# A change to a kernel

A Trainium2 kernel in Tile for eight cores. Each change is traced through the code before it is run; then its result is given, and at the end why.

## The inputs

From the reference program:

~~~python
kernel_name = 'mk_prb_d1_jaxref_r4_40b166'
_drawn_inputs = setup_float32
def setup_float32(seed: int=0):
    np.random.seed(seed)
    _w = jnp.asarray
    def _L0_attn_setup():
        import jax, jax.numpy as jnp
        import numpy as np
        import math
        FACTOR = 1
        key = jax.random.key(0)
        x = jax.random.normal(key, (8, 128, 1024), dtype=jnp.float32)
        return {'x': x}
    _L0_attn_in = _L0_attn_setup()
    def _L0_ffn_setup():
        import jax, jax.numpy as jnp
        import numpy as np
        _TRIPLES = [(1, 2, 3), (1, 4, 5), (1, 7, 6), (2, 4, 6), (2, 5, 7), (3, 4, 7), (3, 6, 5)]
        def _oct_struct():
            S = np.zeros((8, 8, 8), np.float32)
            S[0, 0, 0] = 1.0
            for i in range(1, 8):
                S[0, i, i] = 1.0
                S[i, 0, i] = 1.0
                S[i, i, 0] = -1.0
            for a, b, c in _TRIPLES:
                for x, y, z in ((a, b, c), (b, c, a), (c, a, b)):
                    S[x, y, z] = 1.0
                    S[y, x, z] = -1.0
            return jnp.asarray(S)
        S_OCT = _oct_struct()
        N_EMBD = 1024
        HIDDEN = 2732
        def ternary_dequant(W):
            scale = jnp.mean(jnp.abs(W))
            Wq = scale * jnp.clip(jnp.round(W / scale), -1.0, 1.0)
            return W + jax.lax.stop_gradient(Wq - W)
        def oct_ternary_linear(xp, W):
            Wq = ternary_dequant(W)
            M = jnp.einsum('jik,jod->koid', S_OCT, Wq)
            return jnp.einsum('...id,koid->...ko', xp, M)
        key = jax.random.key(0)
        k1, k2, k3, k4 = jax.random.split(key, 4)
        B, T = (2, 512)
        d8, h8 = (N_EMBD // 8, HIDDEN // 8)
        std_in = 1.0 / np.sqrt(N_EMBD)
        std_h = 1.0 / np.sqrt(HIDDEN)
        return {'x': jax.random.normal(k1, (B, T, N_EMBD), jnp.float32), 'w_gate': jax.random.normal(k2, (8, h8, d8), jnp.float32) * std_in, 'w_up': jax.random.normal(k3, (8, h8, d8), jnp.float32) * std_in, 'w_down': jax.random.normal(k4, (8, d8, h8), jnp.float32) * std_h}
    _L0_ffn_in = _L0_ffn_setup()
    _d = {'L0_attn_x': _L0_attn_in['x'], 'L0_ffn_w_gate': _L0_ffn_in['w_gate'], 'L0_ffn_w_up': _L0_ffn_in['w_up'], 'L0_ffn_w_down': _L0_ffn_in['w_down']}
    _x0 = _d['L0_attn_x']
    _d['L0_attn_x'] = jax.random.normal(jax.random.fold_in(jax.random.key(0), 1), (1, 2048, 1024), dtype=_x0.dtype)
    del _x0
    return _d
def setup_float32(seed=0):
    import zlib
    import numpy as np
    out = dict(_drawn_inputs(seed))
    spreads = {}
    factors = {}
    for name, (base, spread) in spreads.items():
        noise = np.random.default_rng([zlib.crc32(name.encode()), seed]).standard_normal(out[name].shape)
        drawn = base * np.exp(spread * noise) if base else spread * noise
        out[name] = jnp.asarray(drawn.astype(out[name].dtype))
    for name, factor in factors.items():
        out[name] = (out[name] * factor).astype(out[name].dtype)
    return out
def setup_inputs():
    return {k: jnp.asarray(v).astype(jnp.bfloat16) for k, v in setup_float32(0).items()}
~~~

## The kernel

This version passes the check below.

~~~python
import itertools
from contextlib import ExitStack
import numpy as np
import ml_dtypes
from concourse import mybir, bass
from concourse.masks import make_identity
from concourse.libnrt import PhysicalAddress, get_dma_mask_from_physical
from concourse.kernels.custom_comms.subchip_allgather import logical_to_physical_core_id
A = mybir.AluOpType
F = mybir.ActivationFunctionType
BF = mybir.dt.bfloat16
F32 = mybir.dt.float32
U32 = mybir.dt.uint32
L = 1024
H8 = 341
CH = ((0, 128), (128, 128), (256, 85))
NW = 8 * H8 * 128
WARM = (9, 3)
def input_shard_spec():
    eight = ("core_a", "core_b", "hbm")
    return {
        "L0_attn_x": (None, eight, None),
        "L0_ffn_w_gate": (eight, None, None),
        "L0_ffn_w_up": (eight, None, None),
        "L0_ffn_w_down": (None, eight, None),
    }
def _oct_signs():
    sg = np.zeros((8, 8), int)
    sg[0, 0] = 1
    for i in range(1, 8):
        sg[0, i] = sg[i, 0] = 1
        sg[i, i] = -1
    for a, b, c in ((1, 2, 3), (1, 4, 5), (1, 7, 6), (2, 4, 6), (2, 5, 7), (3, 4, 7), (3, 6, 5)):
        for x, y in ((a, b), (b, c), (c, a)):
            sg[x, y] = 1
            sg[y, x] = -1
    return sg
SG = _oct_signs()
def _chi(c, i):
    return -1 if bin(c & i).count("1") & 1 else 1
def _blocks(xv, wv, av):
    flip = lambda v, i: -1 if v and i == 3 else 1
    found = {}
    for A, B, a, e in itertools.product(range(2), range(2), range(4), range(4)):
        bad = []
        for k, i in itertools.product(range(4), range(4)):
            sg = SG[(4 * A + k) ^ (4 * B + i), 4 * B + i]
            if sg != _chi(e, k) * flip(av[A], k) * _chi(a, i) * flip(xv[A, B], i) * flip(wv[A, B], k ^ i):
                bad.append((k, i, sg))
        if len(bad) == 4:
            found.setdefault((A, B), (a, e, bad))
    assert len(found) == 4, sorted(found)
    return found
AB = [(A, B) for A in range(2) for B in range(2)]
GXV, GWV, GAV = {(A, B): 1 - (A ^ B) for A, B in AB}, {k: 1 for k in AB}, (0, 0)
GBLK = _blocks(GXV, GWV, GAV)
DXV, DWV, DAV = {(A, B): 1 - B for A, B in AB}, {(A, B): 1 - A for A, B in AB}, (0, 1)
DBLK = _blocks(DXV, DWV, DAV)
def _tables():
    n = np.arange(512)[:, None] - 511.5
    k = np.arange(1, 513)[None, :]
    ca = np.cos(2 * np.pi * k * n / L)
    cb = np.sin(2 * np.pi * k * n / L)
    kk = np.arange(1, 513)[:, None]
    t = np.arange(1, 513)[None, :]
    ck = np.where(kk == 512, 1.0, 2.0) / L
    cc = -ck * (1.0 - np.cos(2 * np.pi * ((kk * t) % L) / L))
    b = lambda m: np.ascontiguousarray(m.reshape(4, 128, 512).transpose(1, 0, 2)).astype(ml_dtypes.bfloat16)
    return b(ca), b(cb), b(cc)
def kernel(tc, ins, outs):
    nc = tc.nc
    V, S, G, P = nc.vector, nc.scalar, nc.gpsimd, nc.tensor
    x = ins["L0_attn_x"]
    out = outs[0]
    ta, tb, tcc = _tables()
    ta, tb, tcc = (nc.inline_tensor(m, name=nm) for m, nm in ((ta, "dct"), (tb, "dst"), (tcc, "corr")))
    GROUP = [list(range(8))]
    PIECES = [(0, 0, 512), (0, 512, 1024), (1, 0, 512), (1, 512, 768), (1, 768, 1024)]
    with (
        tc.sbuf_pool(name="sb", bufs=1) as pool,
        tc.sbuf_pool(name="wk", bufs=2) as wk,
        tc.psum_pool(name="ps", bufs=1) as ps,
        tc.tile_pool(name="dr", bufs=1, space=bass.MemoryType.DRAM) as dpool,
        ExitStack() as ctx,
    ):
        def bank(i, shape, dtype=F32):
            return ps.tile(shape, dtype, name=f"bank{i}", tag=f"bank{i}")
        def behind(a, b, sync=True):
            a, b = (getattr(i, "ins", i) for i in (a, b))
            cls = mybir.DependencyClass.Sync if sync else mybir.DependencyClass.NoSync
            tc.add_manual_dep(a, b.name, mybir.DependencyInfo(cls, mybir.DependencyReason.DATA), reason="leaves the DMA engines or the engine to the exchange")
        sums = pool.tile([128, 8, 8], F32, name="sums")
        WR = [pool.tile([128, 8, 2 * sz], BF, name=f"wr{c}") for c, (_, sz) in enumerate(CH)]
        DR = pool.tile([128, 8, 4 * 384], BF, name="DR")
        every = [pool.tile([128, 7, c1 - c0], BF, name=f"every{i}") for i, (_, c0, c1) in enumerate(PIECES)]
        cc = ctx.enter_context(tc.collective(replica_groups=GROUP, shared_outs=[sums[:], *[w[:] for w in WR], DR[:], *[e[:] for e in every]], sems=5 + len(PIECES)))
        ident = pool.tile([128, 128], BF, name="ident")
        make_identity(nc, ident[:])
        ones = pool.tile([128, 128], F32, name="ones")
        V.memset(ones[:], 1.0)
        pre = pool.tile([128, 1], F32, name="pre")
        mhalf = pool.tile([128, 1], F32, name="mhalf")
        G.memset(mhalf[:], -0.5)
        rb = pool.tile([128, 2], F32, name="rb")
        G.iota(rb[:], [[128 * 2048, 2]], base=0, channel_multiplier=2048, allow_small_or_imprecise_dtypes=True)
        euler = pool.tile([128, 2, 3], F32, name="euler")
        G.memset(euler[:], float(np.e))
        m192 = pool.tile([128, 1], F32, name="m192")
        V.memset(m192[:], -192.0)
        warm = pool.tile([128, 512], BF, name="warm")
        V.memset(warm[:], 0.0)
        asum = pool.tile([128, 8], F32, name="asum")
        V.memset(asum[:], 0.0)
        SD = pool.tile([128, 4, 3, 8, 16], BF, name="SD")
        tern = pool.tile([128, 3, 2, 4, 16], BF, name="tern")
        half = pool.tile([128, 3, 2, 4, 16], BF, name="half")
        V.memset(SD[64:128, 0:4:3, 2], 0.0)
        V.memset(tern[64:128, 2], 0.0)
        rawm = pool.tile([128, 2, 2, 128], BF, name="rawm")
        rawt = pool.tile([128, 2, 128], BF, name="rawt")
        rawd = pool.tile([128, H8], BF, name="rawd")
        wg, wu = (ins["L0_ffn_" + nm] for nm in ("w_gate", "w_up"))
        main = lambda w: w[0, 0:256, :].rearrange("(c p) d -> p c d", p=128)
        xs = pool.tile([128, 2, 1024], BF, name="xs")
        for t in range(2):
            nc.sync.dma_start(out=xs[:, t], in_=x[0, t * 128:(t + 1) * 128, :])
        nc.scalar.dma_start(out=rawm[:, 1], in_=main(wu))
        nc.scalar.dma_start(out=rawm[:, 0], in_=main(wg))
        nc.sync.dma_start(out=rawd[:], in_=ins["L0_ffn_w_down"].rearrange("j o d -> (j o) d"))
        for m, w in enumerate((wg, wu)):
            nc.sync.dma_start(out=rawt[:85, m], in_=w[0, 256:H8, :])
        CA = pool.tile([128, 4, 512], BF, name="CA", tag="tCA")
        CB = pool.tile([128, 4, 512], BF, name="CB", tag="tCB")
        CC = pool.tile([128, 4, 512], BF, name="CC")
        nc.sync.dma_start(out=CA[:], in_=ta[:])
        late = [nc.sync.dma_start(out=CB[:], in_=tb[:])]
        tot = pool.tile([128, 4], F32, name="tot")
        scale = pool.tile([128, 4], F32, name="scale")
        inv = pool.tile([128, 3], F32, name="inv")
        sud = pool.tile([128, 1], F32, name="sud")
        sud2 = pool.tile([128, 2], F32, name="sud2")
        SW = [pool.tile([128, 2, sz], BF, name=f"sw{c}") for c, (_, sz) in enumerate(CH)]
        st = pool.tile([128, 2, 2, 6], F32, name="st")
        mv = pool.tile([128, 2, 2], F32, name="mv")
        ve = pool.tile([128, 2], F32, name="ve")
        rstd = pool.tile([128, 2], F32, name="rstd")
        xn = pool.tile([128, 2, 1024], BF, name="xn")
        xx = dpool.tile([256, 2, 1024], BF, name="xx")
        early = pool.tile([128, 3, 2048], BF, name="early", tag="early")
        fold = early[:, 0].rearrange("p (e t f) -> p e t f", e=2, t=2)
        fT = early[:, 1].rearrange("p (e c f) -> p e c f", e=2, c=4)
        xu = early[:, 2].rearrange("p (h i f) -> p h i f", h=2, i=4)
        X2 = pool.tile([128, 2, 8, 256], BF, name="X2")
        XH = pool.tile([128, 2, 8, 256], BF, name="XH")
        AX = mybir.AxisListType
        E = mybir.EngineType
        def quantise(aps, eng):
            for ap, m in aps:
                eng.tensor_scalar(ap, ap, inv[:ap.shape[0], m:m + 1], 192.0, A.mult, A.add)
            for ap, m in aps:
                eng.tensor_scalar(ap, ap, 191.0, 193.0, A.max, A.min)
        def spread(c):
            sz = CH[c][1]
            b = bank(1 + c, [128, 2, 128], BF)
            for m in range(2):
                P.transpose(b[:, m, :sz], rawm[:, m, c] if c < 2 else rawt[:sz, m], ident[:sz, :sz])
            return S.activation(SW[c][:], b[:, :, :sz], F.Identity, bias=m192[:])
        def send(c):
            inc = cc.remote_dma_broadcast_einops(WR[c][:], SW[c][:].rearrange("p m o -> p (m o)"), remote_sem=cc.sems[1 + c], repeat="R p f -> S p R f")
            cc.wait_inc(cc.sems[1 + c], inc, acquire=[WR[c][:]])
        def xh(A_, eng):
            for B in range(2):
                v = GXV[A_, B]
                for z in range(2):
                    op = eng.tensor_tensor(XH[:, v, 4 * B + z:4 * B + 4:2], xu[:, B, 0::2], xu[:, B, 3::-2] if v else xu[:, B, 1::2], A.subtract if z else A.add)
            return op
        WH = [pool.tile([128, 8, 2 * sz], BF, name=f"wh{c}") for c, (_, sz) in enumerate(CH)]
        wu_ = {}
        def hadamard(c, eng, level, zs=(0, 1)):
            f = 2 * CH[c][1]
            if level == 0 and zs[0] == 0:
                wu_[c] = pool.tile([128, 2, 4, f], BF, name=f"wu{c}", tag=("wu0", "tCA", "tCB")[c])
            u = wu_[c]
            w = WR[c][:].rearrange("p (h j) f -> p h j f", h=2)
            o = WH[c][:].rearrange("p (h j) f -> p h j f", h=2)
            for z in zs:
                if level == 0:
                    eng.tensor_tensor(u[:, :, 2 * z:2 * z + 2], w[:, :, 0:2], w[:, :, 2:4], A.subtract if z else A.add)
                else:
                    eng.tensor_tensor(o[:, :, z::2], u[:, :, 0::2], u[:, :, 3::-2], A.subtract if z else A.add)
        hT = pool.tile([128, 8, 3, 256], BF, name="hT")
        HH = pool.tile([128, 8, 3, 256], BF, name="HH", tag="early")
        STEPS = [(ch, A_, 0, 256) for ch in range(2) for A_ in range(2)] + [(2, A_, t0, 128) for t0 in (0, 128) for A_ in range(2)]
        KBANK = [(2, 3, 0, 2), (3, 0, 2, 3), (0, 1, 2, 3), (0, 1, 2, 3)] + [(0, 1)] * 4
        CBANK = [(5, 6, 7, 4)] * 4 + [(5, 6), (7, 4)] * 2
        gk, gv, had, sil, up, hu = ({} for _ in range(6))
        small = []
        def tick():
            for f in small.pop(0) if small else ():
                f()
        def corrections(n):
            ch, A_, t0, w = STEPS[n]
            sz, g = CH[ch][1], 512 // w
            banks = iter(CBANK[n])
            for m in range(2):
                for q in range(4 // g):
                    b = had[n, m, q] = bank(next(banks), [128, g, w])
                    i = 0
                    for z in range(g):
                        for B in range(2):
                            for kc, ic, sg in GBLK[A_, B][2]:
                                if kc == g * q + z:
                                    j = (4 * A_ + kc) ^ (4 * B + ic)
                                    P.matmul(b[:sz, z], lhsT=WR[ch][:, j, m * sz:(m + 1) * sz], rhs=X2[:, 0 if sg > 0 else 1, 4 * B + ic, t0:t0 + w], start=i == 0, stop=False, skip_group_check=True)
                                    i += 1
        def scratch(name, shape, w, **kw):
            t = wk.tile([128, int(np.prod(shape)) * 256], BF, name=name, **kw)[:, :int(np.prod(shape)) * w]
            return t.rearrange("p (m c t) -> p m c t", m=shape[0], c=4) if len(shape) == 2 else t.rearrange("p (c t) -> p c t", c=4)
        def products(n, ms=(0, 1)):
            ch, A_, t0, w = STEPS[n]
            sz, g = CH[ch][1], 512 // w
            if ms[0] == 0:
                gk[n] = scratch("gk", (2, 4), w)
            for m in ms:
                for q in range(4 // g):
                    b = bank(KBANK[n][m * (4 // g) + q], [128, g, w])
                    for z in range(g):
                        c = g * q + z
                        for B in range(2):
                            a, e, _ = GBLK[A_, B]
                            P.matmul(b[:sz, z], lhsT=WH[ch][:, 4 * (A_ ^ B) + (c ^ e), m * sz:(m + 1) * sz], rhs=XH[:, GXV[A_, B], 4 * B + (c ^ e ^ a), t0:t0 + w], start=B == 0, stop=B == 1)
                    S.mul(gk[n][:sz, m, g * q:g * q + g], b[:sz], 0.125)
        def combine(n, parts=(slice(0, 2),)):
            ch, A_, t0, w = STEPS[n]
            sz = CH[ch][1]
            gu = scratch("gu", (2, 4), w, bufs=1)
            gv[n] = scratch("gv", (2, 4), w)
            for ms in parts:
                for z in range(2):
                    tick()
                    V.tensor_tensor(gu[:sz, ms, 2 * z:2 * z + 2], gk[n][:sz, ms, 0:2], gk[n][:sz, ms, 2:4], A.subtract if z else A.add)
                for z in range(2):
                    tick()
                    V.tensor_tensor(gv[n][:sz, ms, z::2], gu[:sz, ms, 0::2], gu[:sz, ms, 1::2], A.subtract if z else A.add)
        def inject(n, ms=(0, 1)):
            ch, A_, t0, w = STEPS[n]
            sz, g = CH[ch][1], 512 // w
            if ms[0] == 0:
                sil[n] = scratch("sil", (4,), w)
                up[n] = scratch("up", (4,), w)
            for m in ms:
                for q in range(4 // g):
                    b = had[n, m, q]
                    ks = slice(g * q, g * q + g)
                    P.matmul(b[:sz], lhsT=ident[:sz, :sz], rhs=gv[n][:sz, m, ks], start=False, stop=True, skip_group_check=True)
                    if m == 0:
                        S.activation(sil[n][:sz, ks], b[:sz], F.Silu, scale=scale[:sz, 0:1])
                    else:
                        S.copy(up[n][:sz, ks], b[:sz])
        def multiply(n):
            ch, A_, t0, w = STEPS[n]
            sz, g = CH[ch][1], 512 // w
            ht = hT[:sz, 4 * A_:4 * A_ + 4, ch, t0:t0 + w]
            for q in range(4 // g):
                ks = slice(g * q, g * q + g)
                tick()
                V.tensor_tensor(ht[:, ks], sil[n][:sz, ks], up[n][:sz, ks], A.mult)
            hu[n] = scratch("hu", (4,), w, bufs=3)
            for z in range(2):
                tick()
                V.tensor_tensor(hu[n][:sz, 2 * z:2 * z + 2], ht[:, 0:2], ht[:, 2:4], A.subtract if z else A.add)
        def hidden(n, eng):
            ch, A_, t0, w = STEPS[n]
            sz = CH[ch][1]
            for z in range(2):
                eng.tensor_tensor(HH[:sz, 4 * A_ + z:4 * A_ + 4:2, ch, t0:t0 + w], hu[n][:sz, 0::2], hu[n][:sz, 3::-2] if DXV[0, A_] else hu[n][:sz, 1::2], A.subtract if z else A.add)
        order = ctx.enter_context(ExitStack())
        order.enter_context(tc.manual_schedule(engines={E.DVE, E.Activation, E.Pool, E.PE}))
        S.activation(pre[:], ones[:, 0:1], F.Silu)
        wb = bank(3, [128, 512])
        def idle(n):
            for _ in range(n):
                P.matmul(wb[:], lhsT=warm[:, :128], rhs=warm[:], start=True, stop=True)
        idle(WARM[0])
        nm = pool.tile([128, 2], F32, name="nm")
        ssq = pool.tile([128, 2], F32, name="ssq")
        junk = pool.tile([128, 256], BF, name="junk")
        for h in range(2):
            V.bn_stats(st[:, 0, h], xs[:, 0, h * 512:(h + 1) * 512])
        V.bn_aggr(mv[:, 0], st[:, 0])
        S.activation(xn[:, 1], xs[:, 1], F.Identity, scale=-1.0 / L, accum_out=nm[:, 1:2])
        S.activation(junk[:].rearrange("p (c d) -> p c d", c=2), rawm[:, 0], F.Abs, accum_out=asum[:, 0:1])
        S.activation(xn[:, 1], xs[:, 1], F.Square, bias=nm[:, 1:2], accum_out=ssq[:, 1:2])
        V.tensor_reduce(asum[:, 2:3], rawm[:, 1], AX.XY, A.add, apply_absolute_value=True)
        V.tensor_reduce(asum[:, 4:5], rawd[:], AX.X, A.add, apply_absolute_value=True)
        last = V.tensor_reduce(asum[:85, 1:4:2], rawt[:85], AX.X, A.add, apply_absolute_value=True)
        for d in late:
            behind(d, last)
        G.tensor_scalar(ve[:, 0:1], mv[:, 0, 1:2], 1e-5, None, A.add)
        G.tensor_tensor(rstd[:, 0:1], ve[:, 0:1], mhalf[:], A.pow)
        inc = cc.remote_dma_broadcast_einops(sums[:], asum[:], remote_sem=cc.sems[0], repeat="R p f -> S p R f")
        cc.wait_inc(cc.sems[0], inc, acquire=[sums[:]])
        G.tensor_scalar(ve[:, 1:2], ssq[:, 1:2], 1.0 / L, 1e-5, A.mult, A.add)
        G.tensor_tensor(rstd[:, 1:2], ve[:, 1:2], mhalf[:], A.pow)
        fb = [bank(4 + e, [128, 4, 256], BF) for e in range(2)]
        xb = [bank(6 + h, [128, 4, 256], BF) for h in range(2)]
        tk = [slice(t * 128, (t + 1) * 128) for t in range(2)]
        def norm(t):
            V.tensor_scalar(xn[:, t], xs[:, t], nm[:, t:t + 1] if t else mv[:, 0, 0:1], rstd[:, t:t + 1], A.add if t else A.subtract, A.mult)
        def foldup(t, e):
            V.tensor_tensor(fold[:, e, t], xn[:, t, 0:512], xn[:, t, 1023:511:-1], A.subtract if e else A.add)
        def rows(t):
            for c in range(8):
                P.transpose(xb[c // 4][:, c % 4, tk[t]], xn[:, t, c * 128:(c + 1) * 128], ident[:])
        def folds(t, e):
            for c in range(4):
                P.transpose(fb[e][:, c, tk[t]], fold[:, e, t, c * 128:(c + 1) * 128], ident[:])
        norm(0)
        rows(0)
        for e in range(2):
            foldup(0, e)
            folds(0, e)
        idle(WARM[1])
        norm(1)
        b = bank(0, [128, 64])
        P.matmul(b[:], lhsT=ones[:], rhs=sums[:].rearrange("p r c -> p (r c)"), start=True, stop=True)
        V.tensor_reduce(tot[:], b[:].rearrange("p (r c z) -> p c r z", c=4, z=2), AX.XY, A.add)
        rows(1)
        foldup(1, 0)
        folds(1, 0)
        V.tensor_scalar(scale[:], tot[:], 1.0 / NW, None, A.mult)
        foldup(1, 1)
        folds(1, 1)
        V.reciprocal(inv[:], scale[:, 0:3])
        quantise([(rawm[:, m], m) for m in range(2)], V)
        for c2 in range(2):
            S.copy(fT[:, 0, 2 * c2:2 * c2 + 2], fb[0][:, 2 * c2:2 * c2 + 2])
        spread(0)
        spread(1)
        send(0)
        send(1)
        quantise([(rawt[:85, m], m) for m in range(2)], G)
        quantise([(rawd[:], 2)], G)
        for c2 in range(2):
            S.copy(fT[:, 1, 2 * c2:2 * c2 + 2], fb[1][:, 2 * c2:2 * c2 + 2])
        for q in range(2):
            V.tensor_scalar(X2[:, 0, 4 * q:4 * q + 4], xb[q][:], 2.0, None, A.mult)
        xv_ = X2[:, 0].rearrange("p (h i) t -> p h i t", h=2)
        for z in range(2):
            h2 = V.tensor_tensor(xu[:, :, 2 * z:2 * z + 2], xv_[:, :, 0:2], xv_[:, :, 2:4], A.subtract if z else A.add)
        xh(0, V)
        V.tensor_tensor(sud[:], scale[:, 1:2], scale[:, 2:3], A.mult)
        V.tensor_scalar(sud2[:, 0:1], sud[:], 2.0, None, A.mult)
        V.tensor_scalar(sud2[:, 1:2], sud[:], 0.25, None, A.mult)
        PT = pool.tile([128, 4, 256], BF, name="PT")
        db = [bank(kc, [128, 2, 256]) if kc < 3 else None for kc in range(4)]
        def dft(e, c2, kc):
            for c in (2 * c2, 2 * c2 + 1):
                P.matmul(db[kc][:, e], lhsT=(CA, CB)[e][:, c, kc * 128:(kc + 1) * 128], rhs=fT[:, e, c], start=e == 0 and c == 0, stop=c == 3, skip_group_check=True)
        for c2 in range(2):
            for kc in range(3):
                dft(0, c2, kc)
        sw2 = spread(2)
        send(2)
        behind(nc.sync.dma_start(out=CC[:], in_=tcc[:]), sw2)
        for t in range(2):
            behind(nc.sync.dma_start(out=xx[t * 128:(t + 1) * 128], in_=xn[:, t].unsqueeze(1).to_broadcast([128, 2, 1024])), h2)
        xh(1, G)
        for q in range(2):
            S.mul(X2[:, 1, 4 * q:4 * q + 4], xb[q][:], -2.0)
        for c2 in range(2):
            for kc in range(3):
                dft(1, c2, kc)
        db[3] = bank(3, [128, 2, 256])
        for e in range(2):
            for c2 in range(2):
                dft(e, c2, 3)
        hadamard(0, V, 0)
        for kc in range(4):
            sq = wk.tile([128, 2, 256], BF, name="sq")
            S.activation(sq[:], db[kc][:], F.Square)
            V.tensor_tensor(PT[:, kc], sq[:, 0], sq[:, 1], A.add)
        hadamard(0, V, 1)
        corrections(0)
        b = bank(3, [128, 3, 128], BF)
        for c, (d0, sz) in enumerate(CH):
            P.transpose(b[:sz, c], rawd[:, d0:d0 + sz], ident[:])
        for cs, sz in ((slice(0, 2), 128), (slice(2, 3), 85)):
            S.activation(tern[:sz, cs].rearrange("p c h j o -> p c (h j o)"), b[:sz, cs], F.Identity, bias=m192[:sz])
            S.mul(SD[:sz, 0, cs].rearrange("p c j o -> p c (j o)"), tern[:sz, cs].rearrange("p c h j o -> p c (h j o)"), sud2[:sz, 0:1])
        v8 = pool.tile([128, 2, 8], F32, name="v8")
        i8 = pool.tile([128, 2, 8], U32, name="i8")
        cb = [bank(t, [128, 512]) for t in range(2)]
        for t in range(2):
            for kc in range(4):
                P.matmul(cb[t][:], lhsT=PT[:, kc, tk[t]], rhs=CC[:, kc], start=kc == 0, stop=kc == 3)
        def largest(t):
            V.max(v8[:, t], cb[t][:])
            V.max_index(i8[:, t], v8[:, t], cb[t][:])
        largest(0)
        hadamard(1, G, 0)
        for cs, sz in ((slice(0, 2), 128), (slice(2, 3), 85)):
            V.tensor_scalar(SD[:sz, 3, cs].rearrange("p c j o -> p c (j o)"), SD[:sz, 0, cs].rearrange("p c j o -> p c (j o)"), -1.0, None, A.mult)
        ch_ = lambda ap: ap.rearrange("p c h j o -> p (c h) (j o)")
        for z in range(2):
            V.tensor_tensor(ch_(half[:, :, :, 2 * z:2 * z + 2]), ch_(tern[:, :, :, 0:2]), ch_(tern[:, :, :, 2:4]), A.subtract if z else A.add)
        for wv in range(2):
            for z in range(2):
                dst = SD[:, 1 + wv].rearrange("p c (h j) o -> p (c h) j o", h=2)[:, :, z::2]
                hv = half[:].rearrange("p c h j o -> p (c h) j o")
                V.tensor_tensor(dst, hv[:, :, 0::2], hv[:, :, 3::-2] if wv else hv[:, :, 1::2], A.subtract if z else A.add)
        inc = cc.remote_dma_broadcast_einops(DR[:], SD[:].rearrange("p v c j o -> p (v c j o)"), remote_sem=cc.sems[4], repeat="R p f -> S p R f")
        cc.wait_inc(cc.sems[4], inc, acquire=[DR[:]])
        DV = DR[:].rearrange("p r (v c j o) -> p v c j r o", v=4, c=3, j=8)
        def step(n):
            for m in range(2):
                products(n + 1, (m,))
                inject(n, (m,))
            combine(n + 1)
            multiply(n)
            corrections(n + 1)
        products(0)
        combine(0, (slice(0, 1), slice(1, 2)))
        largest(1)
        products(1)
        combine(1)
        inject(0)
        hadamard(1, G, 1)
        hadamard(2, G, 0)
        hadamard(2, G, 1)
        DV = DR[:].rearrange("p r (v c j o) -> p v c j r o", v=4, c=3, j=8)
        def step(n):
            for m in range(2):
                products(n + 1, (m,))
                inject(n, (m,))
            combine(n + 1)
        tf = pool.tile([128, 2, 3], F32, name="tf")
        msk = pool.tile([128, 2, 3], F32, name="msk")
        n12 = pool.tile([128, 2, 1], F32, name="n12")
        off = pool.tile([128, 2, 2, 3], U32, name="off")
        mir = pool.tile([128, 2, 3], F32, name="mir")
        wt = pool.tile([128, 2, 4], F32, name="wt")
        ws = pool.tile([128, 2], F32, name="ws")
        bc = pool.tile([128, 2, 2], F32, name="bc")
        offset = lambda t, z: V.tensor_scalar(off[:, t, z], (mir if z else tf)[:, t], rb[:, t:t + 1], None, A.add)
        small += [
            [lambda: V.tensor_scalar(tf[:], i8[:, :, 0:3], 1.0, None, A.add)],
            [lambda: V.tensor_scalar(msk[:], tf[:], 512.0, None, A.not_equal), lambda: V.tensor_scalar(mir[:], tf[:], -2.0, 1024.0, A.mult, A.add)],
            [lambda: V.tensor_tensor(n12[:], msk[:, :, 0:1], msk[:, :, 1:2], A.mult), lambda: offset(0, 0)],
            [lambda: V.tensor_scalar(msk[:, :, 2:3], n12[:], -1.0, 1.0, A.mult, A.add), lambda: offset(1, 0)],
            [lambda: V.tensor_tensor(mir[:], mir[:], msk[:], A.mult)],
            [lambda: V.tensor_tensor(mir[:], mir[:], tf[:], A.add)],
            [lambda: offset(0, 1), lambda: offset(1, 1)],
        ]
        multiply(0)
        corrections(1)
        hidden(0, G)
        step(1)
        while small:
            tick()
        G.memset(wt[:, :, 0], 1.0)
        G.tensor_tensor(wt[:, :, 1:4], euler[:], v8[:, :, 0:3], A.pow)
        gat = pool.tile([128, 2, 3, 1024], BF, name="gat")
        xflat = xx[:].flatten().unsqueeze(1)
        def gather(t, z):
            for s in range(3):
                G.indirect_dma_start(out=gat[:, t, s], out_offset=None, in_=xflat, in_offset=bass.IndirectOffsetOnAxis(ap=off[:, t, z, s:s + 1], axis=0),
                                     **(dict(compute_op=A.add) if z else {}))
        gather(0, 0)
        gather(1, 0)
        weight = lambda t: V.tensor_scalar(wt[:, t], wt[:, t], ws[:, t:t + 1], None, A.mult)
        small += [
            [lambda: V.tensor_scalar(msk[:], msk[:], 0.5, 0.5, A.mult, A.add), lambda: V.tensor_scalar(nm[:, 0:1], mv[:, 0, 0:1], -1.0, None, A.mult)],
            [lambda: V.tensor_tensor(wt[:, :, 1:4], wt[:, :, 1:4], msk[:], A.mult)],
            [lambda: V.tensor_reduce(ws[:], wt[:, :, 1:4], AX.X, A.add)],
            [lambda: V.tensor_scalar(ws[:], ws[:], 2.0, 1.0, A.mult, A.add)],
            [lambda: V.reciprocal(ws[:], ws[:])],
            [lambda: weight(0), lambda: weight(1)],
            [lambda: V.tensor_tensor(bc[:, 0], wt[:, :, 0], rstd[:], A.mult)],
            [lambda: V.tensor_tensor(bc[:, 1], bc[:, 0], nm[:], A.mult), lambda: V.tensor_scalar(bc[:, 0], bc[:, 0], 1.0, None, A.add)],
        ]
        multiply(1)
        corrections(2)
        hidden(1, G)
        gather(0, 1)
        gather(1, 1)
        step(2)
        while small:
            tick()
        dg = pool.tile([128, 2, 3, 128], BF, name="dg")
        base = xn
        def diagonals(t):
            for k in range(3):
                S.mul(dg[:, t, k], ident[:], wt[:, t, 1 + k:2 + k])
        def own(t):
            S.activation(base[:, t], xs[:, t], F.Identity, bias=bc[:, 1, t:t + 1], scale=bc[:, 0, t:t + 1])
        ot = xs
        kb, pb, vs = {}, {}, {}
        def down(t, A_, chs, i=None):
            if chs[0] == 0:
                kb[t, A_] = bank(i, [128, 4, 128])
            b = kb[t, A_]
            for ch in chs:
                sz = CH[ch][1]
                for c in range(4):
                    for B in range(2):
                        a, e, _ = DBLK[A_, B]
                        P.matmul(b[:, c], lhsT=HH[:sz, 4 * B + (c ^ e ^ a), ch, tk[t]], rhs=DV[:sz, 1 + DWV[A_, B], ch, 4 * (A_ ^ B) + (c ^ e)],
                                 start=ch == 0 and c == 0 and B == 0, stop=ch == 2, skip_group_check=True)
        def spreadout(t, A_):
            kk = wk.tile([128, 4, 128], BF, name="kk")
            S.activation(kk[:], kb[t, A_][:], F.Copy, scale=sud2[:, 1:2])
            u = wk.tile([128, 4, 128], BF, name="u")
            v = vs[t, A_] = wk.tile([128, 4, 128], BF, name="v")
            for z in range(2):
                V.tensor_tensor(u[:, 2 * z:2 * z + 2], kk[:, 0:2], kk[:, 2:4], A.subtract if z else A.add)
            V.tensor_tensor(v[:, 0::2], u[:, 0::2], u[:, 1::2], A.add)
            if DAV[A_]:
                V.tensor_tensor(v[:, 1], u[:, 0], u[:, 1], A.subtract)
                V.tensor_tensor(v[:, 3], u[:, 3], u[:, 2], A.subtract)
            else:
                V.tensor_tensor(v[:, 1::2], u[:, 0::2], u[:, 1::2], A.subtract)
            V.tensor_tensor(v[:].rearrange("p k o -> p (k o)"), v[:].rearrange("p k o -> p (k o)"), base[:, t, 512 * A_:512 * A_ + 512], A.add)
        def piece(i, chs, at=None):
            t, c0, c1 = PIECES[i]
            A_ = c0 // 512
            if chs[0] == 0:
                pb[i] = bank(at, [128, (c1 - c0) // 128, 128])
            b = pb[i]
            n = 0
            for ch in chs:
                sz = CH[ch][1]
                if ch == 2:
                    for k in range(3):
                        P.matmul(b[:], lhsT=dg[:, t, k], rhs=gat[:, t, k, c0:c1], start=False, stop=False, skip_group_check=True)
                for k8 in range(c0 // 128, c1 // 128):
                    for B in range(2):
                        for kc, ic, sg in DBLK[A_, B][2]:
                            if kc == k8 - 4 * A_:
                                P.matmul(b[:, k8 - c0 // 128], lhsT=hT[:sz, 4 * B + ic, ch, tk[t]], rhs=DV[:sz, 0 if sg > 0 else 3, ch, k8 ^ (4 * B + ic)],
                                         start=ch == 0 and n == 0, stop=ch == 2, skip_group_check=True)
                                n += 1
            if chs[-1] == 2:
                V.tensor_tensor(ot[:, t, c0:c1].rearrange("p (k o) -> p k o", o=128), b[:], vs[t, A_][:, c0 // 128 - 4 * A_:c1 // 128 - 4 * A_], A.add)
        multiply(2)
        corrections(3)
        hidden(2, V)
        step(3)
        multiply(3)
        corrections(4)
        diagonals(0)
        hidden(3, V)
        down(0, 0, (0,), 2)
        step(4)
        multiply(4)
        hidden(4, V)
        own(0)
        corrections(5)
        down(0, 0, (1,))
        piece(0, (0,), 3)
        products(6)
        inject(5)
        multiply(5)
        hidden(5, V)
        combine(6)
        piece(0, (1,))
        corrections(6)
        diagonals(1)
        down(0, 0, (2,))
        spreadout(0, 0)
        piece(0, (2,))
        products(7)
        down(0, 1, (0, 1, 2), 2)
        inject(6)
        combine(7)
        multiply(6)
        hidden(6, V)
        own(1)
        spreadout(0, 1)
        piece(1, (0, 1, 2), 3)
        corrections(7)
        inject(7)
        multiply(7)
        hidden(7, V)
        down(1, 0, (0, 1), 0)
        piece(2, (0, 1), 5)
        down(1, 1, (0, 1), 1)
        down(1, 0, (2,))
        spreadout(1, 0)
        piece(2, (2,))
        down(1, 1, (2,))
        spreadout(1, 1)
        for i in range(3, len(PIECES)):
            piece(i, (0, 1, 2), 3 + i)
        order.close()
        orow = out[0].rearrange("(r t p) d -> p r t d", t=2, p=128)
        stores = "out"
        def store(q, ap, src):
            ins_ = q.dma_start(out=ap, in_=src)
            ins_ = getattr(ins_, "ins", ins_)
            tc.declare_no_dep(ins_, group=stores, reason="the stores write disjoint parts of the output")
            tc.add_to_no_dep_group(stores, ins_)
        for t, c0, c1 in PIECES:
            store(nc.scalar, orow[:, 0, t, c0:c1], ot[:, t, c0:c1])
        for arm in tc.SwitchCoreId([E.Pool, E.SP], n=128):
            r = arm.logical % 8
            phys = [logical_to_physical_core_id(arm.logical - r + q, arm.node_id_4, trn_type="TRN2") for q in range(8)]
            masks = [get_dma_mask_from_physical(phys[q], phys[0]) for q in range(8)]
            pa = PhysicalAddress.from_phys(phys[0])
            for i, (t, c0, c1) in enumerate(PIECES):
                sem = cc.sems[5 + i]
                if r == 0:
                    cc.wait_inc(sem, sum(bin(k).count("1") for k in masks[1:]), acquire=[every[i][:]])
                    store(nc.sync, orow[:, 1:8, t, c0:c1], every[i][:])
                else:
                    cc.remote_dma(every[i][:, r - 1], ot[:, t, c0:c1], remote_sem=sem, pid=pa.pnc, routing_id=pa.rid, dma_engine_mask=masks[r])
~~~

## The check

Each version is built for the chip and then run in the instruction-level simulator with its race detector on. The run must end, and the outputs must be finite and agree with the reference within bounds. A version can fail by a data race, a semaphore race, a deadlock, NaN or inf, wrong values, a read of memory that it has not written, or a refusal by the build. The simulator fills memory that was never written with NaN and refuses most reads of bytes that still belong to an earlier tile. Tile gives a tile its slot at its first write; tiles of one tag take their slots in the order in which the code first writes them, while other ready work may be reordered; a deadlock over slots is found when the kernel is built.

## Change 1, to the kernel above

~~~diff
--- before.py
+++ after.py
@@ -133,7 +133,7 @@
         CB = pool.tile([128, 4, 512], BF, name="CB", tag="tCB")
         CC = pool.tile([128, 4, 512], BF, name="CC")
         nc.sync.dma_start(out=CA[:], in_=ta[:])
-        late = [nc.sync.dma_start(out=CB[:], in_=tb[:])]
+        late = [nc.sync.dma_start(out=m[:], in_=tm[:]) for m, tm in ((CB, tb), (CC, tcc))]
         tot = pool.tile([128, 4], F32, name="tot")
         scale = pool.tile([128, 4], F32, name="scale")
         inv = pool.tile([128, 3], F32, name="inv")
@@ -161,7 +161,7 @@
                 eng.tensor_scalar(ap, ap, 191.0, 193.0, A.max, A.min)
         def spread(c):
             sz = CH[c][1]
-            b = bank(1 + c, [128, 2, 128], BF)
+            b = sb[:, c]
             for m in range(2):
                 P.transpose(b[:, m, :sz], rawm[:, m, c] if c < 2 else rawt[:sz, m], ident[:sz, :sz])
             return S.activation(SW[c][:], b[:, :, :sz], F.Identity, bias=m192[:])
@@ -185,9 +185,10 @@
             o = WH[c][:].rearrange("p (h j) f -> p h j f", h=2)
             for z in zs:
                 if level == 0:
-                    eng.tensor_tensor(u[:, :, 2 * z:2 * z + 2], w[:, :, 0:2], w[:, :, 2:4], A.subtract if z else A.add)
+                    op = eng.tensor_tensor(u[:, :, 2 * z:2 * z + 2], w[:, :, 0:2], w[:, :, 2:4], A.subtract if z else A.add)
                 else:
-                    eng.tensor_tensor(o[:, :, z::2], u[:, :, 0::2], u[:, :, 3::-2], A.subtract if z else A.add)
+                    op = eng.tensor_tensor(o[:, :, z::2], u[:, :, 0::2], u[:, :, 3::-2], A.subtract if z else A.add)
+            return op
         hT = pool.tile([128, 8, 3, 256], BF, name="hT")
         HH = pool.tile([128, 8, 3, 256], BF, name="HH", tag="early")
         STEPS = [(ch, A_, 0, 256) for ch in range(2) for A_ in range(2)] + [(2, A_, t0, 128) for t0 in (0, 128) for A_ in range(2)]
@@ -282,33 +283,29 @@
             for _ in range(n):
                 P.matmul(wb[:], lhsT=warm[:, :128], rhs=warm[:], start=True, stop=True)
         idle(WARM[0])
-        nm = pool.tile([128, 2], F32, name="nm")
-        ssq = pool.tile([128, 2], F32, name="ssq")
         junk = pool.tile([128, 256], BF, name="junk")
-        for h in range(2):
-            V.bn_stats(st[:, 0, h], xs[:, 0, h * 512:(h + 1) * 512])
-        V.bn_aggr(mv[:, 0], st[:, 0])
-        S.activation(xn[:, 1], xs[:, 1], F.Identity, scale=-1.0 / L, accum_out=nm[:, 1:2])
-        S.activation(junk[:].rearrange("p (c d) -> p c d", c=2), rawm[:, 0], F.Abs, accum_out=asum[:, 0:1])
-        S.activation(xn[:, 1], xs[:, 1], F.Square, bias=nm[:, 1:2], accum_out=ssq[:, 1:2])
-        V.tensor_reduce(asum[:, 2:3], rawm[:, 1], AX.XY, A.add, apply_absolute_value=True)
-        V.tensor_reduce(asum[:, 4:5], rawd[:], AX.X, A.add, apply_absolute_value=True)
-        last = V.tensor_reduce(asum[:85, 1:4:2], rawt[:85], AX.X, A.add, apply_absolute_value=True)
+        for t in range(2):
+            for h in range(2):
+                V.bn_stats(st[:, t, h], xs[:, t, h * 512:(h + 1) * 512])
+            V.bn_aggr(mv[:, t], st[:, t])
+            G.tensor_scalar(ve[:, t:t + 1], mv[:, t, 1:2], 1e-5, None, A.add)
+            G.tensor_tensor(rstd[:, t:t + 1], ve[:, t:t + 1], mhalf[:], A.pow)
+        for m in range(2):
+            S.activation(junk[:].rearrange("p (c d) -> p c d", c=2), rawm[:, m], F.Abs, accum_out=asum[:, 2 * m:2 * m + 1])
+        for m in range(2):
+            last = S.activation(junk[:85, 0:128], rawt[:85, m], F.Abs, accum_out=asum[:85, 2 * m + 1:2 * m + 2])
         for d in late:
             behind(d, last)
-        G.tensor_scalar(ve[:, 0:1], mv[:, 0, 1:2], 1e-5, None, A.add)
-        G.tensor_tensor(rstd[:, 0:1], ve[:, 0:1], mhalf[:], A.pow)
+        V.tensor_reduce(asum[:, 4:5], rawd[:], AX.X, A.add, apply_absolute_value=True)
         inc = cc.remote_dma_broadcast_einops(sums[:], asum[:], remote_sem=cc.sems[0], repeat="R p f -> S p R f")
         cc.wait_inc(cc.sems[0], inc, acquire=[sums[:]])
-        G.tensor_scalar(ve[:, 1:2], ssq[:, 1:2], 1.0 / L, 1e-5, A.mult, A.add)
-        G.tensor_tensor(rstd[:, 1:2], ve[:, 1:2], mhalf[:], A.pow)
         fb = [bank(4 + e, [128, 4, 256], BF) for e in range(2)]
         xb = [bank(6 + h, [128, 4, 256], BF) for h in range(2)]
         tk = [slice(t * 128, (t + 1) * 128) for t in range(2)]
         def norm(t):
-            V.tensor_scalar(xn[:, t], xs[:, t], nm[:, t:t + 1] if t else mv[:, 0, 0:1], rstd[:, t:t + 1], A.add if t else A.subtract, A.mult)
+            V.tensor_scalar(xn[:, t], xs[:, t], mv[:, t, 0:1], rstd[:, t:t + 1], A.subtract, A.mult)
         def foldup(t, e):
-            V.tensor_tensor(fold[:, e, t], xn[:, t, 0:512], xn[:, t, 1023:511:-1], A.subtract if e else A.add)
+            (G if e else V).tensor_tensor(fold[:, e, t], xn[:, t, 0:512], xn[:, t, 1023:511:-1], A.subtract if e else A.add)
         def rows(t):
             for c in range(8):
                 P.transpose(xb[c // 4][:, c % 4, tk[t]], xn[:, t, c * 128:(c + 1) * 128], ident[:])
@@ -317,70 +314,66 @@
                 P.transpose(fb[e][:, c, tk[t]], fold[:, e, t, c * 128:(c + 1) * 128], ident[:])
         norm(0)
         rows(0)
+        norm(1)
+        rows(1)
         for e in range(2):
-            foldup(0, e)
-            folds(0, e)
-        idle(WARM[1])
-        norm(1)
+            for t in range(2):
+                foldup(t, e)
+        for t in range(2):
+            folds(t, 0)
         b = bank(0, [128, 64])
         P.matmul(b[:], lhsT=ones[:], rhs=sums[:].rearrange("p r c -> p (r c)"), start=True, stop=True)
+        for t in range(2):
+            folds(t, 1)
+        for e in range(2):
+            for c2 in range(2):
+                S.copy(fT[:, e, 2 * c2:2 * c2 + 2], fb[e][:, 2 * c2:2 * c2 + 2])
+        double = lambda q: V.tensor_scalar(X2[:, 0, 4 * q:4 * q + 4], xb[q][:], 2.0, None, A.mult)
+        double(0)
         V.tensor_reduce(tot[:], b[:].rearrange("p (r c z) -> p c r z", c=4, z=2), AX.XY, A.add)
-        rows(1)
-        foldup(1, 0)
-        folds(1, 0)
         V.tensor_scalar(scale[:], tot[:], 1.0 / NW, None, A.mult)
-        foldup(1, 1)
-        folds(1, 1)
         V.reciprocal(inv[:], scale[:, 0:3])
         quantise([(rawm[:, m], m) for m in range(2)], V)
-        for c2 in range(2):
-            S.copy(fT[:, 0, 2 * c2:2 * c2 + 2], fb[0][:, 2 * c2:2 * c2 + 2])
-        spread(0)
-        spread(1)
-        send(0)
-        send(1)
-        quantise([(rawt[:85, m], m) for m in range(2)], G)
-        quantise([(rawd[:], 2)], G)
-        for c2 in range(2):
-            S.copy(fT[:, 1, 2 * c2:2 * c2 + 2], fb[1][:, 2 * c2:2 * c2 + 2])
-        for q in range(2):
-            V.tensor_scalar(X2[:, 0, 4 * q:4 * q + 4], xb[q][:], 2.0, None, A.mult)
-        xv_ = X2[:, 0].rearrange("p (h i) t -> p h i t", h=2)
-        for z in range(2):
-            h2 = V.tensor_tensor(xu[:, :, 2 * z:2 * z + 2], xv_[:, :, 0:2], xv_[:, :, 2:4], A.subtract if z else A.add)
-        xh(0, V)
-        V.tensor_tensor(sud[:], scale[:, 1:2], scale[:, 2:3], A.mult)
-        V.tensor_scalar(sud2[:, 0:1], sud[:], 2.0, None, A.mult)
-        V.tensor_scalar(sud2[:, 1:2], sud[:], 0.25, None, A.mult)
-        PT = pool.tile([128, 4, 256], BF, name="PT")
-        db = [bank(kc, [128, 2, 256]) if kc < 3 else None for kc in range(4)]
+        db = [bank(kc, [128, 2, 256]) for kc in range(4)]
         def dft(e, c2, kc):
             for c in (2 * c2, 2 * c2 + 1):
                 P.matmul(db[kc][:, e], lhsT=(CA, CB)[e][:, c, kc * 128:(kc + 1) * 128], rhs=fT[:, e, c], start=e == 0 and c == 0, stop=c == 3, skip_group_check=True)
-        for c2 in range(2):
-            for kc in range(3):
-                dft(0, c2, kc)
-        sw2 = spread(2)
-        send(2)
-        behind(nc.sync.dma_start(out=CC[:], in_=tcc[:]), sw2)
-        for t in range(2):
-            behind(nc.sync.dma_start(out=xx[t * 128:(t + 1) * 128], in_=xn[:, t].unsqueeze(1).to_broadcast([128, 2, 1024])), h2)
-        xh(1, G)
+        for kc in range(4):
+            dft(0, 0, kc)
+        sb = bank(4, [128, 3, 2, 128], BF)
+        spread(0)
+        for kc in range(4):
+            dft(0, 1, kc)
+        spread(1)
+        send(0)
+        quantise([(rawt[:85, m], m) for m in range(2)], G)
+        send(1)
+        G.tensor_tensor(sud[:], scale[:, 1:2], scale[:, 2:3], A.mult)
+        G.tensor_scalar(sud2[:, 0:1], sud[:], 2.0, None, A.mult)
+        G.tensor_scalar(sud2[:, 1:2], sud[:], 0.25, None, A.mult)
+        double(1)
+        xv_ = X2[:, 0].rearrange("p (h i) t -> p h i t", h=2)
+        for z in range(2):
+            V.tensor_tensor(xu[:, :, 2 * z:2 * z + 2], xv_[:, :, 0:2], xv_[:, :, 2:4], A.subtract if z else A.add)
+        xh(0, V)
+        quantise([(rawd[:], 2)], V)
+        PT = pool.tile([128, 4, 256], BF, name="PT")
         for q in range(2):
             S.mul(X2[:, 1, 4 * q:4 * q + 4], xb[q][:], -2.0)
-        for c2 in range(2):
-            for kc in range(3):
+        for kc in range(4):
+            for c2 in range(2):
                 dft(1, c2, kc)
-        db[3] = bank(3, [128, 2, 256])
-        for e in range(2):
-            for c2 in range(2):
-                dft(e, c2, 3)
+        spread(2)
+        send(2)
+        xh(1, G)
         hadamard(0, V, 0)
         for kc in range(4):
             sq = wk.tile([128, 2, 256], BF, name="sq")
             S.activation(sq[:], db[kc][:], F.Square)
             V.tensor_tensor(PT[:, kc], sq[:, 0], sq[:, 1], A.add)
-        hadamard(0, V, 1)
+        h0 = hadamard(0, V, 1)
+        for t in range(2):
+            behind(nc.sync.dma_start(out=xx[t * 128:(t + 1) * 128], in_=xn[:, t].unsqueeze(1).to_broadcast([128, 2, 1024])), h0)
         corrections(0)
         b = bank(3, [128, 3, 128], BF)
         for c, (d0, sz) in enumerate(CH):
@@ -388,6 +381,7 @@
         for cs, sz in ((slice(0, 2), 128), (slice(2, 3), 85)):
             S.activation(tern[:sz, cs].rearrange("p c h j o -> p c (h j o)"), b[:sz, cs], F.Identity, bias=m192[:sz])
             S.mul(SD[:sz, 0, cs].rearrange("p c j o -> p c (j o)"), tern[:sz, cs].rearrange("p c h j o -> p c (h j o)"), sud2[:sz, 0:1])
+        nm = pool.tile([128, 2], F32, name="nm")
         v8 = pool.tile([128, 2, 8], F32, name="v8")
         i8 = pool.tile([128, 2, 8], U32, name="i8")
         cb = [bank(t, [128, 512]) for t in range(2)]
@@ -398,7 +392,7 @@
             V.max(v8[:, t], cb[t][:])
             V.max_index(i8[:, t], v8[:, t], cb[t][:])
         largest(0)
-        hadamard(1, G, 0)
+        hadamard(1, G, 0, (0,))
         for cs, sz in ((slice(0, 2), 128), (slice(2, 3), 85)):
             V.tensor_scalar(SD[:sz, 3, cs].rearrange("p c j o -> p c (j o)"), SD[:sz, 0, cs].rearrange("p c j o -> p c (j o)"), -1.0, None, A.mult)
         ch_ = lambda ap: ap.rearrange("p c h j o -> p (c h) (j o)")
@@ -409,6 +403,7 @@
                 dst = SD[:, 1 + wv].rearrange("p c (h j) o -> p (c h) j o", h=2)[:, :, z::2]
                 hv = half[:].rearrange("p c h j o -> p (c h) j o")
                 V.tensor_tensor(dst, hv[:, :, 0::2], hv[:, :, 3::-2] if wv else hv[:, :, 1::2], A.subtract if z else A.add)
+        hadamard(1, V, 0, (1,))
         inc = cc.remote_dma_broadcast_einops(DR[:], SD[:].rearrange("p v c j o -> p (v c j o)"), remote_sem=cc.sems[4], repeat="R p f -> S p R f")
         cc.wait_inc(cc.sems[4], inc, acquire=[DR[:]])
         DV = DR[:].rearrange("p r (v c j o) -> p v c j r o", v=4, c=3, j=8)
@@ -426,6 +421,9 @@
         combine(1)
         inject(0)
         hadamard(1, G, 1)
+        wt = pool.tile([128, 2, 4], F32, name="wt")
+        G.memset(wt[:, :, 0], 1.0)
+        G.tensor_tensor(wt[:, :, 1:4], euler[:], v8[:, :, 0:3], A.pow)
         hadamard(2, G, 0)
         hadamard(2, G, 1)
         DV = DR[:].rearrange("p r (v c j o) -> p v c j r o", v=4, c=3, j=8)
@@ -439,7 +437,6 @@
         n12 = pool.tile([128, 2, 1], F32, name="n12")
         off = pool.tile([128, 2, 2, 3], U32, name="off")
         mir = pool.tile([128, 2, 3], F32, name="mir")
-        wt = pool.tile([128, 2, 4], F32, name="wt")
         ws = pool.tile([128, 2], F32, name="ws")
         bc = pool.tile([128, 2, 2], F32, name="bc")
         offset = lambda t, z: V.tensor_scalar(off[:, t, z], (mir if z else tf)[:, t], rb[:, t:t + 1], None, A.add)
@@ -454,12 +451,9 @@
         ]
         multiply(0)
         corrections(1)
-        hidden(0, G)
         step(1)
         while small:
             tick()
-        G.memset(wt[:, :, 0], 1.0)
-        G.tensor_tensor(wt[:, :, 1:4], euler[:], v8[:, :, 0:3], A.pow)
         gat = pool.tile([128, 2, 3, 1024], BF, name="gat")
         xflat = xx[:].flatten().unsqueeze(1)
         def gather(t, z):
@@ -468,9 +462,10 @@
                                      **(dict(compute_op=A.add) if z else {}))
         gather(0, 0)
         gather(1, 0)
+        hidden(0, G)
         weight = lambda t: V.tensor_scalar(wt[:, t], wt[:, t], ws[:, t:t + 1], None, A.mult)
         small += [
-            [lambda: V.tensor_scalar(msk[:], msk[:], 0.5, 0.5, A.mult, A.add), lambda: V.tensor_scalar(nm[:, 0:1], mv[:, 0, 0:1], -1.0, None, A.mult)],
+            [lambda: V.tensor_scalar(msk[:], msk[:], 0.5, 0.5, A.mult, A.add), lambda: V.tensor_scalar(nm[:], mv[:, :, 0], -1.0, None, A.mult)],
             [lambda: V.tensor_tensor(wt[:, :, 1:4], wt[:, :, 1:4], msk[:], A.mult)],
             [lambda: V.tensor_reduce(ws[:], wt[:, :, 1:4], AX.X, A.add)],
             [lambda: V.tensor_scalar(ws[:], ws[:], 2.0, 1.0, A.mult, A.add)],
@@ -481,7 +476,6 @@
         ]
         multiply(1)
         corrections(2)
-        hidden(1, G)
         gather(0, 1)
         gather(1, 1)
         step(2)
@@ -543,9 +537,10 @@
             if chs[-1] == 2:
                 V.tensor_tensor(ot[:, t, c0:c1].rearrange("p (k o) -> p k o", o=128), b[:], vs[t, A_][:, c0 // 128 - 4 * A_:c1 // 128 - 4 * A_], A.add)
         multiply(2)
+        hidden(1, V)
         corrections(3)
+        step(3)
         hidden(2, V)
-        step(3)
         multiply(3)
         corrections(4)
         diagonals(0)
~~~

### Trace

1. The diff in order.
 - `late` gains CC/tcc; the later CC load goes.
 - `spread` takes `sb[:, c]` in place of banks 1 to 3.
 - `hadamard` returns its last op.
 - Statistics: both token halves use bn_stats on V, with rstd on G. The absolute sums of `rawm[:, 1]` and rawt move to S with `accum_out`, and `last` becomes an S op. `ssq` goes; `nm` moves.
 - `norm` subtracts `mv[:, t]`; `foldup` with e=1 runs on G.
 - The middle block is reordered: `idle(WARM[1])` goes, `db` takes banks 0-3 at once, `sb` takes bank 4, `sud` goes to G, rawd is quantised on V, and the xx stores wait on `h0`.
 - `hadamard(1, ..., 0)` is split between G and V.
 - `wt` and its pow move earlier on G.
 - `hidden(0)`, `hidden(1)` and `hidden(2)` move; hidden(1) moves to V.

2. Can the CC load wait in a circle? `behind(d, last)` holds CB and CC until the S sum of `rawt[:85, 1]`. That sum needs rawt, whose DMAs are written earlier on sync than CA, CB and CC, plus the V memset of asum. Neither needs CB or CC. CC is read only by the `cb[t]` matmuls, much later, and has its own tag. Closed.

3. Do the sums land in the right columns? m=0 writes column 0 from rawm and column 1 from rawt; m=1 writes columns 2 and 3; V writes column 4. The old code used 0, 2, `1:4:2` and 4. The memset leaves columns 5-7, and rows 85-127 of columns 1 and 3, at zero. `"p (r c z) -> p c r z"` with z=2 pairs (0,1), (2,3), (4,5), so scale 0, 1, 2 mean gate, up, down. `junk[:85, 0:128]` matches `rawt[:85, m]` at [85,128]. The four junk writes share one engine. The accumulators are F32, and the Trainium skill's page on ScalarE activation tables gives the accumulator output as the fp32 results added along the free dim.

4. Are mean and rstd written before use for t=1? `st[:, 1, 0]`, `st[:, 1, 1]`, then `mv[:, 1]`, `ve[:, 1:2]` and `rstd[:, 1:2]` are all written in the loop before `norm(1)`. The old column held minus the mean and was added; now the mean is subtracted. `nm` is created before the `small` lists and filled by `nm[:] = -mv[:, :, 0]`, shapes [128,2] on both sides. Its reader is the eighth entry, `bc[:, 1]`; its writer is the first. No reader of ssq or of the old nm remains.

5. G operands. `foldup(t, 1)` reads xn forward and reversed and writes fold, all SBUF. `sud` reads scale and `sud2` reads `sud`, both in SBUF. rawt quantisation stays on G. No G operand is PSUM, so the engine-access rule holds.

6. Bank 4. `fb[0]` is [128,4,256] bf16, 2048 bytes. `sb` is [128,3,2,128] bf16, 3*2*128*2 = 1536 bytes, in the same bank. Its first write, the transpose of spread(0), needs the `fT[:, 0]` copies finished; those S copies precede spread(0)'s activation in S order and depend only on folds(t,0), earlier on PE. The variable `sb` is bound before the first `spread` call. For c=2 the transpose writes 85 elements, an odd count that zeroes one half-word after the last; column 85 of `sb[:, 2, m]` is unread and the next m starts at column 128.

7. Does spread(1) collide in bank 4 with S still reading `sb[:, 0]`? PE writes and S reads one bank with disjoint columns, which the Trainium skill's PSUM page calls a collision if simultaneous. Both accesses are to one tile, and Tile orders same-bank accesses by two engines within a tensor. `sb` is written only by these bf16 transposes, which do not accumulate, so cleared bits harm nothing here. The next holder of bank 4 is the fourth `CBANK[0]` entry in corrections(0), after spread(2) in PE order.

8. `db` in banks 0-3. db[0] follows `b` of 64 columns, read by the `tot` reduce; the V order reaches that reduce after double(0), which needs only rows. db[3] follows `wb`, whose last writer is now idle(9). In each bank the first matmul, e=0 c=0, has start=True; trips c=1,2,3 add, and e=1 c=0 has start=False on columns whose bits the start cleared, so it overwrites; e=1 c=3 ends it. The spread transposes sit in bank 4 and clear no db bits. Later, `cb` takes banks 0 and 1 and the rawd transpose bank 3, each after the Square readers.

9. Could the queues block each other in this block? PE: rows, folds e=0, the sums matmul (remote), folds e=1, dft, spread. V: tot waits on that matmul, then quantises rawm, which spread(0) needs. G: the asum broadcast, then the two e=1 folds, send(0), rawt quantise, send(1). send(0) needs spread(0), which needs V's rawm and S's copies of fb[1]; those need G's folds, placed before send(0). spread(2) needs rawt, quantised before send(1), and send(1) needs only spread(1), earlier on PE. No circle.

10. X2 and xb. double(0) and double(1) write `X2[:, 0]` before xu reads it; S.mul writes `X2[:, 1]` before corrections(0). XH rows for A_=0 come from V, for A_=1 from G, both before their products.

11. The xx stores wait on h0, an earlier V op that needs WR[0] from the peers. Nothing behind those stores feeds h0. The gathers read xx as a tracked DRAM tile, and `own`, which overwrites xn, is written after the stores.

12. The split hadamard. `zs[0] == 0` on G creates `wu_[1]` in tag tCA after all CA matmuls; the V call with `(1,)` finds that tile and fills `2:4`. Level 1 on G reads both halves. V needs WR[1], whose send precedes. `(0,)` and `(1,)` together cover both z.

13. `wt`: both v8 halves are written by largest(0) and largest(1), before the pow on G in program order; memset fills column 0 and pow 1:4. Its first V use is in the second `small` list.

14. Is a hu slot exhausted? bufs=3: multiply(0), (1), (2) fill three slots. hidden(0,G) stands before multiply(1), hidden(1,V) after multiply(2), and hidden(2) before multiply(3). multiply(3) needs one slot back, from hidden(1) or hidden(2), both earlier on V, or from hidden(0), which sits behind two gathers on G; those need xx and `off`, and the `while small` drain has already issued every offset on V. multiply(4) likewise has hidden(1), hidden(2) and hidden(3) earlier on V. HH's first write is hidden(0), after every reader of `early`. down(0,0,(0,)) needs steps 0 and 1, both written earlier. Closed.

15. Weighing. No step leaves an unwritten read, an unordered access or a circular wait. The riskiest new access is the shared `sb` in bank 4; the single tile and its tracked same-bank dependencies close it, with the hu slots second, closed by hidden(1) and hidden(2) preceding multiply(3) on V. The forecast is that the version should pass.

Verdict before the run: it passes the check (chance of passing: 87 in 100).

### Result

The version passed the check.

## Why change 1 passed

A near version deadlocked:

~~~text
concourse.bass_interp.DeadlockException: Deadlock detected!
Tile bank4_379 (needed by I-380, InstMatmult from kernel.py::166) is waiting for a slot of tag 'bank4' (without tag= or offset=, a tile's tag is its name) of pool 'ps' (bufs=1); all of that tag's slots are held by bank4_374.
If the tiles on a line above must be live at the same time, raise bufs= for their tag or give some of them another tag.
Core 0, ins I-381, InstMatmult from kernel.py::166 deadlocked waiting for instruction I-380, InstMatmult from kernel.py::166 to start in instruction I-381
[cut]
~~~

From that version to this one (the hunks that bear on the fault; 10 others are left out):

~~~diff
--- before.py
+++ after.py
@@ -162,5 +162,5 @@
         def spread(c):
             sz = CH[c][1]
-            b = bank(5 if c == 1 else 4, [128, 2, 128], BF)
+            b = sb[:, c]
             for m in range(2):
                 P.transpose(b[:, m, :sz], rawm[:, m, c] if c < 2 else rawt[:sz, m], ident[:sz, :sz])
@@ -333,24 +339,24 @@
             for c in (2 * c2, 2 * c2 + 1):
                 P.matmul(db[kc][:, e], lhsT=(CA, CB)[e][:, c, kc * 128:(kc + 1) * 128], rhs=fT[:, e, c], start=e == 0 and c == 0, stop=c == 3, skip_group_check=True)
-        for c2 in range(2):
-            for kc in range(4):
-                dft(0, c2, kc)
+        for kc in range(4):
+            dft(0, 0, kc)
+        sb = bank(4, [128, 3, 2, 128], BF)
         spread(0)
+        for kc in range(4):
+            dft(0, 1, kc)
         spread(1)
         send(0)
         quantise([(rawt[:85, m], m) for m in range(2)], G)
         send(1)
-        quantise([(rawd[:], 2)], G)
-        for q in range(2):
-            V.tensor_scalar(X2[:, 0, 4 * q:4 * q + 4], xb[q][:], 2.0, None, A.mult)
+        G.tensor_tensor(sud[:], scale[:, 1:2], scale[:, 2:3], A.mult)
+        G.tensor_scalar(sud2[:, 0:1], sud[:], 2.0, None, A.mult)
+        G.tensor_scalar(sud2[:, 1:2], sud[:], 0.25, None, A.mult)
+        double(1)
         xv_ = X2[:, 0].rearrange("p (h i) t -> p h i t", h=2)
         for z in range(2):
             V.tensor_tensor(xu[:, :, 2 * z:2 * z + 2], xv_[:, :, 0:2], xv_[:, :, 2:4], A.subtract if z else A.add)
         xh(0, V)
-        V.tensor_tensor(sud[:], scale[:, 1:2], scale[:, 2:3], A.mult)
-        V.tensor_scalar(sud2[:, 0:1], sud[:], 2.0, None, A.mult)
-        V.tensor_scalar(sud2[:, 1:2], sud[:], 0.25, None, A.mult)
+        quantise([(rawd[:], 2)], V)
         PT = pool.tile([128, 4, 256], BF, name="PT")
-        xh(1, G)
         for q in range(2):
             S.mul(X2[:, 1, 4 * q:4 * q + 4], xb[q][:], -2.0)
@@ -358,4 +364,7 @@
             for c2 in range(2):
                 dft(1, c2, kc)
+        spread(2)
+        send(2)
+        xh(1, G)
         hadamard(0, V, 0)
         for kc in range(4):
@@ -367,6 +376,4 @@
             behind(nc.sync.dma_start(out=xx[t * 128:(t + 1) * 128], in_=xn[:, t].unsqueeze(1).to_broadcast([128, 2, 1024])), h0)
         corrections(0)
-        spread(2)
-        send(2)
         b = bank(3, [128, 3, 128], BF)
         for c, (d0, sz) in enumerate(CH):
~~~

The place most likely to break is bank 4, which five users share up to that point: `fb[0]`, the three calls of `spread`, and the fourth tile of `corrections(0)`, since `CBANK[0]` is `(5, 6, 7, 4)`.

This version takes one tile for all three calls of `spread`, `sb = bank(4, [128, 3, 2, 128], BF)`, 1536 of the bank's 2048 bytes. It also writes `spread(2)` and `send(2)` before `hadamard(0, V, 0)` and `corrections(0)`. The last transpose and its S reader therefore need nothing later, `sb` is released, and only then does `corrections(0)` take the slot.

The near version wrote `corrections(0)` first and `spread(2)` second, with a fresh `bank(5 if c == 1 else 4, ...)`. The correction tile stays open until `inject(0)` adds the last matmul and S reads it, and `inject(0)` stands behind `spread(2)` in PE's manual order. So the transpose waited for a slot that only a later PE instruction could free. The message fits: I-380, from `kernel.py::166` (the `P.transpose` line of `spread`), waits for `bank4_379` while `bank4_374` holds the single slot; that tile is the correction's: the four numbers between the two tiles, 375 to 378, match the four matmuls of the fourth tile of `corrections(0)`, and `spread(2)` is the next line of the near version. The deciding rule, one slot per tag with `bufs=1`, comes from the message and the code.

The trace in hindsight. The forecast was right. Step 7 decided it: it names the next holder of bank 4 as the fourth `CBANK[0]` entry, "after spread(2) in PE order", which is exactly what the near version reversed. Step 15 credits the single tile and its tracked dependencies, and leaves that order unsaid.

The recounts agree: 2048 and 1536 bytes, eight entries in the second `small` list, nine idle matmuls, three `hu` slots.

Step 9 places the broadcasts on G, although their issuing engine is not printed. The pass settles, for the simulator, the doubts of steps 9 and 14 about queue circles and `hu` slots. A run on the chip is not run.

To carry over. When a transpose or other user of a one-slot PSUM tag is moved under a manual order, check that no accumulation tile of that tag is still open, with its closing matmul later on the same engine.
